# A change to a kernel

A Trainium2 kernel in raw Bass. Each change is traced through the code before it is run; then its result is given, and at the end why.

## The inputs

The reference program's inputs, by name, type and shape:

~~~text
x: float32 [4, 256, 256]
ctx_2048: float32 [4, 256, 256]
mask_Bx1xS2_ff0: float32 [4, 1, 256]
mask_BxSxS2_ff0: float32 [4, 256, 256]
L0_attn_Wq: float32 [256, 3072]
L0_attn_Wkv_a: float32 [256, 128]
L0_attn_kv_norm_w: float32 [64]
L0_attn_Wkv_b: float32 [64, 4096]
L0_attn_Wo: float32 [2048, 256]
L0_ffn_W: float32 [256, 256]
L0_ffn_gate_w: float32 [8, 256]
L0_ffn_A: float32 [8, 16, 256]
L0_ffn_B: float32 [8, 256, 16]
L1_attn_Wq: float32 [256, 2048]
L1_attn_Wk: float32 [256, 128]
L1_attn_Wv: float32 [256, 128]
L1_attn_Wo: float32 [2048, 256]
L1_xattn_Wq: float32 [256, 256]
L1_xattn_bq: float32 [256]
L1_xattn_Wkv: float32 [256, 512]
L1_xattn_bkv: float32 [512]
L1_xattn_Wp: float32 [256, 256]
L1_xattn_bp: float32 [256]
L1_ffn_lut: float32 [16]
L1_ffn_gate_idx: int32 [688, 256]
L1_ffn_up_idx: int32 [688, 256]
L1_ffn_down_idx: int32 [256, 688]
L2_attn_pre_norm_w: float32 [256]
L2_attn_w_a: float32 [256, 256]
L2_attn_w_i: float32 [256, 256]
L2_attn_w_v: float32 [256, 256]
L2_attn_out_proj_w: float32 [256, 256]
L2_attn_decay_bias: float32 [256]
L2_attn_ffn_norm_w: float32 [256]
L2_attn_w_gate_up: float32 [256, 2048]
L2_attn_w_down: float32 [1024, 256]
L2_xattn_w: float32 [256]
L2_xattn_u: float32 [256]
L2_ffn_gate_w: float32 [1024, 256]
L2_ffn_gate_b: float32 [1024]
L2_ffn_val_w: float32 [1024, 256]
L2_ffn_val_b: float32 [1024]
L2_ffn_out_w: float32 [256, 1024]
L2_ffn_out_b: float32 [256]
L3_attn_w_qkv: float32 [256, 768]
L3_attn_b_qkv: float32 [768]
L3_attn_w_out: float32 [256, 256]
L3_attn_b_out: float32 [256]
L3_xattn_wq: float32 [256, 256]
L3_xattn_bq: float32 [256]
L3_xattn_wk: float32 [256, 256]
L3_xattn_bk: float32 [256]
L3_xattn_wv: float32 [256, 256]
L3_xattn_bv: float32 [256]
L3_xattn_wo: float32 [256, 256]
L3_xattn_bo: float32 [256]
L3_ffn_W1: float32 [7, 256, 256]
L3_ffn_Wg: float32 [7, 256, 256]
L3_ffn_W2: float32 [7, 256, 256]
L3_ffn_Ws1: float32 [256, 256]
L3_ffn_Wsg: float32 [256, 256]
L3_ffn_Ws2: float32 [256, 256]
L3_ffn_gate_w: float32 [256, 7]
L3_ffn_gate_b: float32 [7]
L3_ffn_biases: float32 [7]
~~~

## The kernel

This version passes the check below. Parts that the changes do not touch are left out, as marked.

~~~python
import math
import numpy as np
import concourse.bass as bass
from concourse import mybir
from concourse.alu_op_type import AluOpType as ALU
ACT = mybir.ActivationFunctionType
AX = mybir.AxisListType
F32 = mybir.dt.float32
BF16 = mybir.dt.bfloat16
F16 = mybir.dt.float16
I16 = mybir.dt.int16
I32 = mybir.dt.int32
U32 = mybir.dt.uint32
P = 128
NB, S, D = 4, 256, 256
TB = S // P
# ... lines 17 to 19 left out
H = 16
# ... lines 21 to 28 left out
HD = D // H
# ... lines 30 to 37 left out
HG, GROUPS = 4, H // 4
UNITS = GROUPS * NB * 2
# ... lines 40 to 43 left out
    def up(self, *key):
        self.n += self.step
        if key:
            self.at[key] = self.n
        return self.sem, self.step
# ... lines 49 to 52 left out
def emit(programs, meet):
    asked = {p: next(p) for p in programs}
    while asked:
        moved = False
        for p in list(asked):
            while p in asked and asked[p] is not MEET and tuple(asked[p][1:]) in asked[p][0].at:
# ... lines 59 to 64 left out
        if asked and all(x is MEET for x in asked.values()):
# ... lines 66 to 72 left out
        if not moved:
            raise RuntimeError(str([(p.__name__, x if x is MEET else (x[0].sem.name, x[1:])) for p, x in asked.items()]))
# ... lines 75 to 88 left out
    def take(self, cols, dt=F32):
        words = cols if dt in (F32, I32, U32) else -(-cols // 2)
        r = self.region[:, self.at:self.at + words]
        self.at += words
        assert self.at <= self.region.shape[1], (self.at, self.region.shape)
        return r if dt == F32 else r.bitcast(dt)
# ... lines 95 to 98 left out
def build(nc, d, out):
# ... lines 100 to 106 left out
    banks = [Bank(x[:, c * 512:(c + 1) * 512]) for x in pair for c in range(2)] + [Bank(x) for x in rest_]
# ... lines 108 to 136 left out
    def views(n):
        ar = Cut(arena_a if n in (0, 3, 6, 9, 11) else arena_b)
        if n == 0:
            W["wkva"], W["knw"], W["rope_c"], W["rope_s"] = ar.take(KH * 128), ar.take(LORA), ar.take(TB * HR), ar.take(TB * HR)
            W["wq0"], W["wfo"], W["tri"], W["otb0"] = ar.take(KH * H * 128), ar.take(8 * D), ar.take(P, BF16), ar.take(1024)
            tmp = Cut(arena_b)
            W["wkb"], W["wqn"], W["wvb"], W["wo0"] = tmp.take(H * LORA), tmp.take(H * D), tmp.take(H * LORA), tmp.take(H * D)
# ... lines 144 to 163 left out
        if n == 9:
            W["wqkv9"], W["bqkv9"], W["wo9"], W["bo9"] = ar.take(KH * 3 * D), ar.take(3 * D), ar.take(GROUPS * D), ar.take(D)
# ... lines 166 to 182 left out
    def load(n):
        up = loaded[n].up if n in loaded else None
        if n == 0:
# ... lines 186 to 189 left out
            sp.dma_start(W["wq0"].rearrange("p (g k c) -> p g k c", g=GROUPS, k=KH)[:, :, :, 256:512],
                         d["L0_wrope"].rearrange("p (g k c) -> p g k c", g=GROUPS, k=KH)).then_inc(*up())
# ... lines 192 to 248 left out
    ts, vs, as_, gs = signal("tensor_steps"), signal("vector_steps"), signal("scalar_steps"), signal("gpsimd_steps")
# ... lines 250 to 256 left out
    def rsqrt(dst, src, tmp):
        v.wait_ge(*vs.now())
        v.tensor_scalar(dst.bitcast(I32), src.bitcast(I32), -0.5, float(0x5F3759DF), ALU.mult, ALU.add).then_inc(*vs.up())
        for _ in range(3):
            v.wait_ge(*vs.now())
            v.scalar_tensor_tensor(tmp, dst, -0.5, dst, ALU.mult, ALU.mult).then_inc(*vs.up())
            v.wait_ge(*vs.now())
            v.tensor_tensor(tmp, tmp, src, ALU.mult).then_inc(*vs.up())
            v.wait_ge(*vs.now())
            v.scalar_tensor_tensor(dst, tmp, 1.5, dst, ALU.add, ALU.mult).then_inc(*vs.up())
# ... lines 267 to 285 left out
    def norm_scalar(s, nf, bank_of=None):
        nm = tiny[:, 0:8]
        a.wait_ge(*(yield vs, s, "scale"))
        for b in range(NB):
            i = 2 * b + 1
            a.activation(nf[:, i * D:(i + 1) * D], x[:, i * D:(i + 1) * D], ACT.Identity,
                         scale=rs[:, i:i + 1], bias=nm[:, i:i + 1]).then_inc(*normed_a.up(s, b))
            if bank_of and b % 2:
                a.wait_ge(*(yield turned, s, b))
                a.copy(*copied_t(b, banks[bank_of(b)].f)).then_inc(*xt_a.up(s, b))
# ... lines 296 to 319 left out
        for _ in range(n):
# ... lines 321 to 352 left out
    def some(steps, n):
        for _ in range(n):
            answer = None
            while True:
# ... lines 357 to 360 left out
                if asks is None:
# ... lines 362 to 364 left out
    q_in_psum, q_t_v, q_t_a = signal("q_turned"), signal("q_t_by_vector"), signal("q_t_by_scalar")
    scored, neg_max, exped = signal("scores"), signal("negated_maxima"), signal("exponentials")
    p_in_psum, p_t_v, p_t_a = signal("probabilities_turned"), signal("probabilities_t_by_vector"), signal("probabilities_t_by_scalar")
    mixed, normed_o = signal("values_mixed"), signal("heads_normed")
    o_in_psum, o_t_v, o_t_a = signal("heads_turned"), signal("heads_t_by_vector"), signal("heads_t_by_scalar")
    out_made, out_added = signal("output_products"), signal("outputs_added")
    SCORE_BANKS = [banks[2], banks[3], banks[7]]
    class Attention:
        def __init__(self, s, dt, dv, scale, causal, outs=None, q_cols=0, depth=2):
# ... lines 374 to 379 left out
            self.oc = [w.take(TB * HG * dv) for _ in range(2)] if outs is None else outs
# ... lines 381 to 393 left out
    def mix_tensor(A, n, v_of):
        _, b, p, m = unit(n)
# ... lines 396 to 403 left out
        ins.then_inc(*mixed.up(A.s, n))
    def mix_vector(A, n, o4):
        _, b, p, m = unit(n)
# ... lines 407 to 412 left out
        v.wait_ge(*(yield mixed, A.s, n))
# ... lines 414 to 425 left out
    def probability_turns_vector(A, n):
        c = len(A.blocks) * P
        v.wait_ge(*(yield p_in_psum, A.s, n, 0))
        if n >= 2:
            v.wait_ge(*(yield mixed, A.s, n - 2))
        v.tensor_copy(A.pt[2 * n % 4][:, 0:c], banks[4].f[:, 0:c]).then_inc(*p_t_v.up(A.s, n))
    def probability_turns_scalar(A, n):
        c = len(A.blocks) * P
        a.wait_ge(*(yield p_in_psum, A.s, n, 1))
        if n >= 2:
            a.wait_ge(*(yield mixed, A.s, n - 2))
        a.copy(A.pt[(2 * n + 1) % 4][:, 0:c], banks[5].f[:, 0:c]).then_inc(*p_t_a.up(A.s, n))
# ... lines 438 to 455 left out
    def exponentials_scalar(A, n, src_of=score_bank):
        k = n % 2
        for hh in range(2):
# ... lines 459 to 464 left out
            for i in range(TB):
                c = slice(A.ko[i], A.ko[i] + A.kw[i])
                ins = a.activation(e[:, c], src[:, c], ACT.Exp, bias=A.mx[k][:, 2 * hh + i:2 * hh + i + 1], scale=A.scale,
# ... lines 468 to 470 left out
    def sums_vector(A, n):
        v.wait_ge(*(yield exped, A.s, n, 1))
        if n >= 2:
            v.wait_ge(*(yield shared, A.s, n - 2, 1))
        v.reciprocal(A.rl[n % 2], A.ls[n % 2]).then_inc(*vs.up(A.s, "sums", n))
# ... lines 476 to 491 left out
    def heads_tensor(A, n, moves):
        t.wait_ge(*(yield p_t_v, A.s, n))
        t.wait_ge(*(yield p_t_a, A.s, n))
        if n:
            t.wait_ge(*(yield o_t_v, A.s, n - 1))
        for out_, lhs_t, rhs, first, last in moves:
            ins = t.matmul(out_, lhs_t, rhs, start=first, stop=last)
        ins.then_inc(*mixed.up(A.s, n))
    def heads_vector(A, n, dst, src):
        v.wait_ge(*(yield mixed, A.s, n))
        if n >= 4:
            v.wait_ge(*(yield out_made, A.s, n // 2 - 2))
        v.tensor_copy(dst, src).then_inc(*o_t_v.up(A.s, n))
    def heads_product_tensor(A, m, blocks, weight):
# ... lines 506 to 508 left out
        t.wait_ge(*(yield o_t_v, A.s, 2 * m + 1))
        for i in range(TB):
            ins = products(t, y.f[:, i * D:(i + 1) * D], [(o[:, i * P:(i + 1) * P], weight(m // 4, j)) for j, o in enumerate(blocks)])
        ins.then_inc(*out_made.up(A.s, m))
    def heads_product_vector(A, m):
        b = m % 4
        v.wait_ge(*(yield out_made, A.s, m))
# ... lines 516 to 518 left out
    def l0_attention():
# ... lines 520 to 523 left out
        qb = [c2.take(TB * HG * P) for _ in range(2)]
# ... lines 525 to 530 left out
        wq = W["wq0"].rearrange("p (g k c) -> p g k c", g=GROUPS, k=KH)
        A = Attention(s, F32, LORA, (NOPE + ROPE) ** -0.5, True, outs=(), q_cols=512, depth=3)
        ot = [[W["otb0"][:, (2 * i + p) * S:(2 * i + p + 1) * S] for p in range(2)] for i in range(2)]
# ... lines 534 to 541 left out
        def tensor():
# ... lines 543 to 557 left out
            for gg in range(GROUPS):
# ... lines 559 to 562 left out
                for i in range(HG):
                    h = gg * HG + i
# ... lines 565 to 572 left out
                for i in range(HG):
                    h, hh = gg * HG + i, i % 2
# ... lines 575 to 578 left out
            for n in range(UNITS + 8):
# ... lines 580 to 589 left out
                if 0 <= n - 2 < UNITS:
# ... lines 591 to 597 left out
                    turns(t, id_f, [(bank.f[:, (hh * TB + i) * P:(hh * TB + i + 1) * P],
                                     qb[b % 2][:, i * 512 + (2 * p + hh) * P:i * 512 + (2 * p + hh + 1) * P])
                                    for hh in range(2) for i in range(TB)]).then_inc(*q_in_psum.up(s, u))
# ... lines 601 to 614 left out
                if 0 <= n - 8 and n % 2 == 0:
                    m = (n - 8) // 2
                    yield from heads_product_tensor(A, m, ot[m % 2], lambda g_, j: W["wfo"][:, g_ * 512 + j * D:g_ * 512 + (j + 1) * D])
            yield MEET
            yield MEET
        def vector():
# ... lines 621 to 643 left out
            for n in range(UNITS + 8):
                if 0 <= n - 4 < UNITS:
                    yield from sums_vector(A, n - 4)
                if 0 <= n - 6 < UNITS:
                    u = n - 6
                    yield from heads_vector(A, u, ot[u // 2 % 2][u % 2], banks[6].f[:, 0:S])
                if n < UNITS and n % 2 == 0:
                    _, b, _, m = unit(n)
                    q = qb[b % 2].rearrange("p (t h c) -> p t h c", t=TB, h=HG)
                    for i in range(TB):
# ... lines 654 to 657 left out
                        cos, sin = rc[:, i:i + 1, :].broadcast_to([P, HG, HR]), rsn[:, i:i + 1, :].broadcast_to([P, HG, HR])
# ... lines 659 to 664 left out
                if 0 <= n - 2 < UNITS and n % 2:
                    u = n - 2
                    v.wait_ge(*(yield q_in_psum, s, u))
# ... lines 668 to 670 left out
                if 0 <= n - 5 < UNITS:
                    yield from probability_turns_vector(A, n - 5)
# ... lines 673 to 682 left out
        def scalar():
# ... lines 684 to 690 left out
            for b in range(NB):
                a.wait_ge(*(yield ts, s, "kt", b))
                a.copy(kt_[:, b * S:(b + 1) * S], banks[6 + b % 2].f[:, 0:S]).then_inc(*as_.up(s, "kt", b))
            for gg in range(GROUPS):
                a.wait_ge(*(yield ts, s, "wq", gg))
                a.copy(wq[:, gg, :, 0:256], banks[gg % 2].f.rearrange("p (k c) -> p k c", k=KH)).then_inc(*as_.up(s, "wq", gg))
                a.wait_ge(*(yield ts, s, "wo", gg))
                a.copy(W["wfo"][:, gg * 512:(gg + 1) * 512], banks[2 + gg % 2].f).then_inc(*as_.up(s, "wo", gg))
            yield MEET
            for n in range(UNITS + 8):
                if n < UNITS and n % 2 == 0:
                    _, b, _, m = unit(n)
                    q = qb[b % 2].rearrange("p (t h c) -> p t h c", t=TB, h=HG)
                    for i in range(TB):
                        a.wait_ge(*(yield q_made, s, m, i))
                        if m >= 2 and i == 0:
                            a.wait_ge(*(yield q_in_psum, s, 2 * (m - 2) + 1))
                        a.copy(q[:, i, :, 0:LORA], A.bank01["q", m, i].f[:, 0:256].rearrange("p (h c) -> p h c", c=LORA)).then_inc(*q_lora.up(s, m, i))
                if 0 <= n - 2 < UNITS and n % 2 == 0:
                    u = n - 2
                    a.wait_ge(*(yield q_in_psum, s, u))
                    if u >= 2:
                        a.wait_ge(*(yield scored, s, u - 2, 1))
                    a.copy(A.qt[u % 2], A.bank01["qt", u].f).then_inc(*q_t_a.up(s, u))
                if 0 <= n - 5 < UNITS:
                    yield from probability_turns_scalar(A, n - 5)
# ... lines 717 to 720 left out
        def gpsimd():
# ... lines 722 to 735 left out
            for n in range(UNITS + 8):
                if n < UNITS and n % 2 == 0:
                    _, b, _, m = unit(n)
                    q = qb[b % 2].rearrange("p (t h c) -> p t h c", t=TB, h=HG)
# ... lines 740 to 782 left out
    def l0_cross():
# ... lines 784 to 799 left out
        def vector():
# ... lines 801 to 810 left out
            v.wait_ge(*(yield gs, s, "bias"))
# ... lines 812 to 817 left out
        def scalar():
            yield from norm_scalar(s, nf)
            for b in range(NB):
                a.wait_ge(*(yield turned, s, b))
                a.copy(xqt.rearrange("p (k c) -> p k c", k=KH)[:, :, b * S:(b + 1) * S],
                       banks[b].h[:, 0:KH * S].rearrange("p (k c) -> p k c", k=KH)).then_inc(*xt_a.up(s, b))
            yield MEET
        def gpsimd():
# ... lines 826 to 830 left out
            g.tensor_tensor(x3, x3, W["bias1"].rearrange("p (b o c) -> p b o c", b=NB, o=1).broadcast_to([P, NB, TB, D]),
                            ALU.add).then_inc(*gs.up(s, "bias"))
# ... lines 833 to 847 left out
    def gates_vector(G_, s):
# ... lines 849 to 865 left out
        if G_.biases is not None:
# ... lines 867 to 896 left out
    def l0_ffn():
# ... lines 898 to 954 left out
        def scalar():
            yield from norm_scalar(s, nf, low)
            yield from gates_scalar(G_, s)
            for b in range(NB):
# ... lines 959 to 961 left out
                a.copy(hwt[b % 2], banks[b % 2].f[:, 0:TB * P]).then_inc(*as_.up(s, "hwt", b))
# ... lines 963 to 969 left out
    def l1_attention():
# ... lines 971 to 974 left out
        qb = [c2.take(TB * HG * HD1) for _ in range(2)]
        A = Attention(s, F32, HD1, HD1 ** -0.5, False, outs=(), depth=3)
        ot = [[big_a[:, (4 * i + h) * S:(4 * i + h + 1) * S] for h in range(HG)] for i in range(2)]
# ... lines 978 to 984 left out
        def tensor():
# ... lines 986 to 999 left out
            for n in range(UNITS + 6):
                if 0 <= n - 4 < UNITS:
                    yield from heads_tensor(A, n - 4, head_moves(n - 4))
                if n < UNITS and n % 2 == 0:
                    gg, b, _, m = unit(n)
                    for hp in range(HG // 2):
# ... lines 1006 to 1027 left out
                if 0 <= n - 6 and n % 2 == 0:
                    m = (n - 6) // 2
                    yield from heads_product_tensor(A, m, ot[m % 2], lambda g_, j: W["wo3"][:, g_ * 1024 + j * D:g_ * 1024 + (j + 1) * D])
            yield MEET
            yield MEET
        def vector():
# ... lines 1034 to 1039 left out
            for n in range(UNITS + 6):
                if 0 <= n - 2 < UNITS:
                    yield from sums_vector(A, n - 2)
# ... lines 1043 to 1045 left out
                if 0 <= n - 3 < UNITS:
                    yield from probability_turns_vector(A, n - 3)
# ... lines 1048 to 1057 left out
        def scalar():
            yield from norm_scalar(s, nf, low)
            for b in range(NB):
                a.wait_ge(*(yield ts, s, "k", b))
                a.copy(kt[:, b * S:(b + 1) * S], banks[6 + b % 2].f[:, 0:S]).then_inc(*as_.up(s, "k", b))
            yield MEET
            for n in range(UNITS + 6):
                if n < UNITS and n % 2 == 0:
                    _, b, _, m = unit(n)
                    for hp in range(HG // 2):
# ... lines 1068 to 1070 left out
                        a.copy(qb[b % 2][:, hp * 512:(hp + 1) * 512], A.bank01["q", m, hp].f).then_inc(*q_lora.up(s, m, hp))
                if 0 <= n - 3 < UNITS:
                    yield from probability_turns_scalar(A, n - 3)
# ... lines 1074 to 1097 left out
    def l1_cross():
# ... lines 1099 to 1122 left out
        def heads(r):
            return r.rearrange("p (h c) -> p h c", c=HD)
        def each(r):
            return bcast(r.rearrange("p (h o) -> p h o", o=1), HD)
# ... lines 1127 to 1132 left out
        def tensor():
# ... lines 1134 to 1169 left out
            for n in range(N + 7):
# ... lines 1171 to 1180 left out
                if 0 <= n - 7 < N:
# ... lines 1182 to 1186 left out
                    products(t, banks[6 + h % 2].f[:, i * HD:(i + 1) * HD],
                             [(pt[u % 6][:, j * P:(j + 1) * P], vi[:, h * HD + j * D:h * HD + j * D + HD]) for j in range(NT)]).then_inc(*mixed.up(s, u))
# ... lines 1189 to 1192 left out
        def vector():
            yield from norm_vector(s, nf, high)
            v.wait_ge(*(yield loaded[4], "all"))
            for b in range(NB):
                for which in range(2):
                    dst, bank, bias = ((kv if which else qv)[b % 2], banks[2 * which + b % 2], W["bk4" if which else "bq4"])
# ... lines 1199 to 1201 left out
                    v.tensor_tensor(dst.rearrange("p (t c) -> p t c", t=TB), bank.f.rearrange("p (t c) -> p t c", t=TB),
                                    bias.rearrange("p (o c) -> p o c", o=1).broadcast_to([P, TB, D]), ALU.add).then_inc(*vs.up(s, "kv" if which else "q", b))
                    s1 = sc[2 + b % 2][:, 32:64] if which else sq[:, b * 32:(b + 1) * 32]
                    r1 = sc[which * 2 + b % 2][:, 0:32]
                    f = 1.0 if which else HD ** -0.5
# ... lines 1207 to 1246 left out
            for n in range(N + 8):
# ... lines 1248 to 1254 left out
                if 0 <= n - 7 < N and at(n - 7)[1] == NT - 1:
# ... lines 1256 to 1263 left out
                    v.wait_ge(*(yield mixed, s, n - 7))
                    v.tensor_tensor(oc.rearrange("p (i f) -> p i f", i=NT)[:, :, h * HD:(h + 1) * HD],
                                    banks[6 + h % 2].f[:, 0:NT * HD].rearrange("p (i f) -> p i f", i=NT), each(r_), ALU.mult).then_inc(*normed_o.up(s, h))
# ... lines 1267 to 1271 left out
        def scalar():
            yield from norm_scalar(s, nf, high)
            a.wait_ge(*(yield loaded[4], "all"))
            for k in range(KH):
                for c in range(2):
                    a.wait_ge(*(yield ts, s, "v", k, c))
                    a.activation(vtf[:, k * 1024 + c * 512:k * 1024 + (c + 1) * 512], banks[2 * k + c].f, ACT.Identity,
                                 bias=W["bv4"][:, k:k + 1]).then_inc(*as_.up(s, "v", k, c))
            a.wait_ge(*(yield gs, s, "zeros"))
            for b in range(NB):
                for n in range(3):
# ... lines 1283 to 1286 left out
                    for i in range(TB):
                        a.copy(slots4(kx, b * TB + i)[:, :, :, n, :], pairs(kt_[b % 2] if n else kv[b % 2], i)).then_inc(*as_.up())
# ... lines 1289 to 1291 left out
            a.copy(svb, banks[4].f[:, 0:D]).then_inc(*as_.up(s, "svb"))
            for k in range(KH):
                for c in range(2):
                    z = 2 * k + c
                    a.wait_ge(*(yield ts, s, "vi", z))
                    a.copy(vi.rearrange("p (i f) -> p i f", i=NT)[:, c * 4:c * 4 + 4, k * P:(k + 1) * P],
                           banks[4 + (k + c) % 2].h[:, 0:512].rearrange("p (i f) -> p i f", i=4)).then_inc(*as_.up(s, "vi", z))
            yield MEET
            for n in range(N):
# ... lines 1301 to 1305 left out
                a.activation(eb[n % 4], wide[n % 3], ACT.Exp, bias=mx[:, z:z + 1], scale=sq[:, h + i * 16:h + i * 16 + 1],
# ... lines 1307 to 1311 left out
        def gpsimd():
# ... lines 1313 to 1317 left out
            for b in range(NB):
                g.wait_ge(*(yield vs, s, "clipped", 0, b))
                for i in range(TB):
                    g.tensor_scalar(slots4(qx, b * TB + i), pairs(qv[b % 2], i).rearrange("p r e (o c) -> p r e o c", o=1).broadcast_to([P, H // 2, 2, 4, HD]),
# ... lines 1322 to 1344 left out
        def sync():
            yield MEET
            turn_pair(0)
            for n in range(N):
# ... lines 1349 to 1354 left out
                if n >= 6:
                    sp.wait_ge(*(yield mixed, s, n - 6))
# ... lines 1357 to 1363 left out
    def output_of_all_tensor(O):
        for b in range(NB + 1):
            if b:
# ... lines 1367 to 1369 left out
                for i in range(TB):
                    t.wait_ge(*(yield (o_t_a if i else o_t_v), O.s, c))
                    ins = products(t, banks[2 + c % 2].f[:, i * D:(i + 1) * D],
                                   [(O.bufs[(2 * c + i) % 4][:, j * P:(j + 1) * P], O.weight(j)) for j in range(KH)])
                ins.then_inc(*out_made.up(O.s, c))
            if b < NB:
                o = O.outs[:, b * CB:(b + 1) * CB]
                if O.scale is not None:
                    t.wait_ge(*(yield vs, O.s, "scaled", b))
                for i in range(TB):
                    if b:
                        t.wait_ge(*(yield (o_t_a if i else o_t_v), O.s, b - 1))
                    turns(t, id_f, [(banks[i].f[:, j * P:(j + 1) * P], o[:, i * D + j * P:i * D + (j + 1) * P]) for j in range(KH)]).then_inc(*o_in_psum.up(O.s, b, i))
    def output_of_all_vector(O):
        for b in range(NB + 1):
            if b:
                v.wait_ge(*(yield out_made, O.s, b - 1))
                finish(O.s, b - 1, banks[2 + (b - 1) % 2].f)
            if b < NB:
                if O.scale is not None:
# ... lines 1390 to 1392 left out
                if b >= 2:
                    v.wait_ge(*(yield out_made, O.s, b - 2))
                v.tensor_copy(O.bufs[2 * b % 4][:, 0:D], banks[0].f[:, 0:D]).then_inc(*o_t_v.up(O.s, b))
    def output_of_all_scalar(O):
        for b in range(NB):
            a.wait_ge(*(yield o_in_psum, O.s, b, 1))
            if b >= 2:
                a.wait_ge(*(yield out_made, O.s, b - 2))
            a.copy(O.bufs[(2 * b + 1) % 4][:, 0:D], banks[1].f[:, 0:D]).then_inc(*o_t_a.up(O.s, b))
# ... lines 1402 to 1469 left out
    def gated_scalar(F):
        for n in range(NT + 1):
# ... lines 1472 to 1477 left out
            if 0 <= n - 1 < NT:
# ... lines 1479 to 1482 left out
                for dst, src in hidden_turned(F, i, 1):
                    ins = a.copy(dst, src)
# ... lines 1485 to 1511 left out
    def l2_attention():
# ... lines 1513 to 1529 left out
        def scaled_turn_scalar(part, b):
            a.wait_ge(*(yield turned, s, part, b))
            a.copy(*copied_t(b, banks[6 + b % 2].f)).then_inc(*xt_a.up(s, part, b))
# ... lines 1533 to 1568 left out
        def vector():
            v.wait_ge(*(yield loaded[6], "all"))
            v.tensor_scalar(ndb, W["db6"], -1.0, None, ALU.mult).then_inc(*vs.up(s, "bias"))
# ... lines 1572 to 1640 left out
        def scalar():
# ... lines 1642 to 1644 left out
            a.wait_ge(*(yield vs, s, "bias"))
            for b in range(NB):
                z = buf[b][0]
                a.wait_ge(*(yield ts, s, "aiv", b, 0))
                for k2 in range(KH):
                    ins = a.activation(z[:, k2 * S:(k2 + 1) * S], banks[b % 2].f[:, k2 * S:(k2 + 1) * S], ACT.Exp, scale=-1.0, bias=ndb[:, k2:k2 + 1])
# ... lines 1651 to 1653 left out
            for b in range(NB):
# ... lines 1655 to 1657 left out
                a.activation(z, z, ACT.Ln, bias=1.0).then_inc(*as_.up(s, "ln", b))
# ... lines 1659 to 1704 left out
    def l2_cross():
# ... lines 1706 to 1786 left out
        def scalar():
            yield from norm_scalar(s, nf, low)
            for n in range(NB + 1):
# ... lines 1790 to 1797 left out
                if n < NB:
# ... lines 1799 to 1807 left out
                    for k in range(KH):
                        a.activation(seg(e1)[:, k], seg(e1)[:, k], ACT.Exp, bias=W["wu7"][:, KH + k:KH + k + 1]).then_inc(*as_.up(s, "e1", b, k))
# ... lines 1810 to 1844 left out
    def quantise(dst, src, inv, tmp, hi=127.0):
        v.tensor_scalar(tmp, src, inv, MAGIC, ALU.mult, ALU.add).then_inc(*vs.up())
        v.wait_ge(*vs.now())
        return v.tensor_scalar(dst, tmp, MAGIC, hi, ALU.subtract, ALU.min)
# ... lines 1849 to 1866 left out
    def integers_scalar(s, dst_t):
        for b in range(NB):
            a.wait_ge(*(yield turned, s, b))
            a.copy(dst_t.rearrange("p (k c) -> p k c", k=KH)[:, :, b * S:(b + 1) * S],
                   banks[b % 2].h[:, 0:KH * S].rearrange("p (k c) -> p k c", k=KH)).then_inc(*xt_a.up(s, b))
    def ternary_vector(s, n, dst, src, cols, gm, tmp):
# ... lines 1873 to 1878 left out
        v.tensor_scalar(tmp, src, gm[:, 1:2], MAGIC, ALU.mult, ALU.add).then_inc(*vs.up())
        v.wait_ge(*vs.now())
        v.tensor_scalar(tmp, tmp, MAGIC, 1.0, ALU.subtract, ALU.min).then_inc(*vs.up())
        v.wait_ge(*vs.now())
        v.tensor_scalar(dst, tmp, -1.0, None, ALU.max).then_inc(*vs.up(s, "weights", n))
    rounded_ = signal("hidden_rounded")
    def l2_ffn():
# ... lines 1886 to 1976 left out
                    v.tensor_scalar(do_[:, i:i + 1], do_[:, i:i + 1], 1e-5, 1.0 / 127.0, ALU.max, ALU.mult).then_inc(*vs.up())
                    v.wait_ge(*vs.now())
                    v.reciprocal(io[:, i:i + 1], do_[:, i:i + 1]).then_inc(*vs.up(s, "inverse", i))
                    v.wait_ge(*vs.now())
                    v.tensor_scalar(do_[:, i:i + 1], do_[:, i:i + 1], gam[:, 4:5], None, ALU.mult).then_inc(*vs.up())
                if 0 <= n - 2 < NT:
                    i = n - 2
                    v.wait_ge(*(yield rounded_, s, i))
                    if i >= 3:
                        v.wait_ge(*(yield h_in_psum, s, i - 3, 1))
                    v.tensor_scalar(hq[i % 3], rnd[i % 2], MAGIC, 127.0, ALU.subtract, ALU.min).then_inc(*vs.up(s, "hidden", i))
                if 0 <= n - 4 < NT and (n - 4) % TB == TB - 1:
                    b = (n - 4) // TB
                    y = banks[6 + b % 2]
                    v.wait_ge(*(yield gs, s, "x"))
                    v.wait_ge(*(yield down_made, s, n - 4))
                    v.wait_ge(*vs.now())
                    for i in range(b * TB, (b + 1) * TB):
                        xs = x[:, i * D:(i + 1) * D]
                        v.scalar_tensor_tensor(xs, y.f[:, i % TB * D:(i % TB + 1) * D], do_[:, i:i + 1], xs, ALU.mult, ALU.add).then_inc(*added.up(s, b, i % TB))
                    v.wait_ge(*added.now())
                    statistics(b)
            yield MEET
        def scalar():
            yield from norm_scalar(s, nf)
            yield from integers_scalar(s, xqt)
            for n in range(NT + 3):
                if n < NT:
                    a.wait_ge(*(yield hid_up, s, n, 0, 1))
                    a.activation(ga[n % 3], ga[n % 3], ACT.Silu).then_inc(*silued.up(s, n))
                if 0 <= n - 3 < NT:
                    i = n - 3
                    a.wait_ge(*(yield h_in_psum, s, i, 1))
                    if i >= 2:
                        a.wait_ge(*(yield down_made, s, i - 2))
                    a.copy(tw[(2 * i + 1) % 4], banks[5].h[:, 0:512]).then_inc(*h_t_a.up(s, i))
            yield MEET
        def gpsimd():
            g.wait_ge(*(yield normed_v, s, NB - 1))
            g.wait_ge(*(yield normed_a, s, NB - 1))
            g.wait_ge(*(yield loaded[8], "all"))
            g.tensor_tensor(x8, x8, rows8(W["bo8"]), ALU.add).then_inc(*gs.up(s, "x"))
            for n in range(NT + 1):
                if n < NT:
                    g.wait_ge(*(yield silued, s, n))
                    g.wait_ge(*(yield hid_up, s, n, 1, 1))
                    g.tensor_tensor(ga[n % 3], ga[n % 3], va[n % 2], ALU.mult).then_inc(*gated_.up(s, n))
                if n:
                    i = n - 1
                    g.wait_ge(*gated_.now())
                    g.wait_ge(*(yield vs, s, "inverse", i))
                    if i >= 2:
                        g.wait_ge(*(yield vs, s, "hidden", i - 2))
                    g.tensor_scalar(rnd[i % 2], ga[i % 3], io[:, i:i + 1], MAGIC, ALU.mult, ALU.add).then_inc(*rounded_.up(s, i))
            yield MEET
        def sync():
            load(9)
            yield MEET
        return tensor, vector, scalar, gpsimd, sync
    Q_SLOTS = ((0, 3), (3, 6), (6, 8))
    K_SLOTS = ((0, 3, 6), (1, 4, 7), (2, 5))
    part_a, part_v, rest_of = signal("query_parts"), signal("key_parts"), signal("part_rests")
    masked = signal("scores_masked")
    class Narrow:
        def __init__(self, A, s_, qx, kx, tmp, outs):
            self.A, self.s_, self.qx, self.kx, self.tmp = A, s_, qx, kx, tmp
            self.outs = outs.rearrange("p (b t c) -> p b t c", b=NB, t=TB)
        def place(self, n):
# ... lines 2045 to 2051 stand in the diff
        return r.rearrange("p t (h c) -> p t h c", h=HG)
    def slots(r):
        return r.rearrange("p (t h s c) -> p t h s c", t=TB, h=HG, s=8)
    def parts_vector(N, m, n):
        cur, k5 = N.current(m, n), slots(N.kx[m % 2])
        if n:
            v.wait_ge(*(yield rest_of, N.A.s, m, n - 1))
        ks = K_SLOTS[n]
        for i in range(TB):
            src = cur[:, i, 64:128].rearrange("p (h o c) -> p h o c", h=HG, o=1)
            ins = v.tensor_copy(k5[:, i, :, ks[0]:ks[-1] + 1:3, :], src.broadcast_to([P, HG, len(ks), HD]))
        ins.then_inc(*part_v.up(N.A.s, m, n))
    def parts_scalar(N, m, n):
        cur, q5 = N.current(m, n), slots(N.qx[m % 2])
        if n:
            a.wait_ge(*(yield rest_of, N.A.s, m, n - 1))
        lo, hi = Q_SLOTS[n]
        for i in range(TB):
            src = cur[:, i, 0:64].rearrange("p (h o c) -> p h o c", h=HG, o=1)
            ins = a.copy(q5[:, i, :, lo:hi, :], src.broadcast_to([P, HG, hi - lo, HD]))
        ins.then_inc(*part_a.up(N.A.s, m, n))
    def parts_gpsimd(N, m, n):
        cur, t3 = N.current(m, n), N.current(m, 1)
        q5, k5 = slots(N.qx[m % 2]), slots(N.kx[m % 2])
        g.wait_ge(*(yield part_a, N.A.s, m, n))
        g.tensor_tensor(by_head(t3[:, :, 0:64]), by_head(cur[:, :, 0:64]), q5[:, :, :, Q_SLOTS[n][0], :], ALU.subtract)
        g.wait_ge(*(yield part_v, N.A.s, m, n))
        g.tensor_tensor(by_head(t3[:, :, 64:128]), by_head(cur[:, :, 64:128]), k5[:, :, :, K_SLOTS[n][0], :], ALU.subtract).then_inc(*rest_of.up(N.A.s, m, n))
    def narrow_turns_tensor(N, u):
        A = N.A
        _, b, p, m = unit(u)
        bank, empty = A.next_bank(("qt", u), (q_t_v if u % 2 else q_t_a, A.s, u))
        t.wait_ge(*(yield part_a, A.s, m, 2))
        t.wait_ge(*(yield part_v, A.s, m, 2))
        if empty:
            t.wait_ge(*(yield empty))
        turns(t, id_b, [(bank.h[:, z * 512 + (hh * TB + i) * P:z * 512 + (hh * TB + i + 1) * P],
                         x_[m % 2][:, (i * HG + 2 * p + hh) * P:(i * HG + 2 * p + hh + 1) * P])
                        for z, x_ in enumerate((N.qx, N.kx)) for hh in range(2) for i in range(TB)]).then_inc(*q_in_psum.up(A.s, u))
    def narrow_turned(N, u):
        return N.A.qt[u % 2], N.A.bank01["qt", u].h
    def narrow_scores_tensor(N, u, empties, mask_tile=None):
        A = N.A
        qt = A.qt[u % 2]
        t.wait_ge(*(yield (q_t_v if u % 2 else q_t_a), A.s, u))
        for hh in range(2):
            if free := score_bank_free(A, u, hh, empties):
                t.wait_ge(*(yield free))
            for i in range(TB):
                o = score_bank(u, hh)[:, i * S:(i + 1) * S]
                lq, kk = qt[:, (hh * TB + i) * P:(hh * TB + i + 1) * P], qt[:, 512 + hh * S:512 + (hh + 1) * S]
                if mask_tile is not None and i == 0:
                    t.matmul(o[:, 0:P], lq, kk[:, 0:P], start=True, stop=True)
                    ins = t.matmul(o[:, P:], *mask_tile, start=True, stop=True)
                else:
                    ins = t.matmul(o, lq, kk, start=True, stop=True)
            ins.then_inc(*scored.up(A.s, u, hh))
    def narrow_tensor(N, project, empties, mask_tile=None):
        for n in range(UNITS + 6):
            if 0 <= n - 3 < UNITS:
                yield from narrow_turns_tensor(N, n - 3)
            if 0 <= n - 4 < UNITS:
                yield from narrow_scores_tensor(N, n - 4, empties, mask_tile)
            if n < UNITS and n % 2 == 0:
                yield from project(n // 2)
            if 0 <= n - 6 < UNITS:
                yield from mix_tensor(N.A, n - 6, N.value)
            if 0 <= n - 5 < UNITS:
                yield from probability_turns_tensor(N.A, n - 5)
    def narrow_vector(N, project, maxima):
        A = N.A
        for n in range(UNITS + 6):
            if 0 <= n - 3 < UNITS and n % 2 == 0:
                u = n - 3
                v.wait_ge(*(yield q_in_psum, A.s, u))
                if u >= 2:
                    v.wait_ge(*(yield scored, A.s, u - 2, 1))
                v.tensor_copy(*narrow_turned(N, u)).then_inc(*q_t_v.up(A.s, u))
            if 0 <= n - 4 < UNITS:
                yield from maxima(n - 4)
            if 0 <= n - 1 < UNITS and n % 2 == 0:
                yield from parts_vector(N, n // 2 - 1, 2)
            if n < UNITS and n % 2 == 0:
                yield from project(n // 2)
                yield from parts_vector(N, n // 2, 0)
            if n < UNITS and n % 2:
                yield from parts_vector(N, n // 2, 1)
            if 0 <= n - 6 < UNITS:
                yield from mix_vector(A, n - 6, N.place(n - 6))
            if 0 <= n - 5 < UNITS:
                yield from probability_turns_vector(A, n - 5)
    def narrow_scalar(N, projected, src_of):
        A = N.A
        for n in range(UNITS + 6):
            if 0 <= n - 3 < UNITS and n % 2:
                u = n - 3
                a.wait_ge(*(yield q_in_psum, A.s, u))
                if u >= 2:
                    a.wait_ge(*(yield scored, A.s, u - 2, 1))
                a.copy(*narrow_turned(N, u)).then_inc(*q_t_a.up(A.s, u))
            if 0 <= n - 1 < UNITS and n % 2 == 0:
                yield from parts_scalar(N, n // 2 - 1, 2)
            if n < UNITS and n % 2 == 0:
                a.wait_ge(*(yield projected, A.s, "qkv", n // 2))
                yield from parts_scalar(N, n // 2, 0)
            if n < UNITS and n % 2:
                yield from parts_scalar(N, n // 2, 1)
            if 0 <= n - 5 < UNITS:
                yield from probability_turns_scalar(A, n - 5)
            if 0 <= n - 4 < UNITS:
                yield from exponentials_scalar(A, n - 4, src_of)
    def qkv_free(A, m):
        if m >= 2:
            v.wait_ge(*(yield q_in_psum, A.s, 2 * (m - 2) + 1))
        if m >= 4:
            v.wait_ge(*(yield mixed, A.s, 2 * (m - 4) + 1))
    def l3_attention():
        s = "l3a"
        nf = big_a[:, 0:NB * CB]
# ... lines 2171 to 2180 stand in the diff
        MASKED = -10000.0 * HD ** 0.5
# ... lines 2182 to 2188 stand in the diff
            return m // GROUPS, m % GROUPS
        def qkv_tensor(m):
            b, gg = batch_and_group(m)
            bank, empty = A.next_bank(("q", m), (vs, s, "values", m))
            if empty:
                t.wait_ge(*(yield empty))
            for i in range(TB):
                ins = products(t, bank.f[:, i * 192:(i + 1) * 192],
                               [(lhs(xt, b * TB + i, k), W["wqkv9"][:, gg * 384 + k * 192:gg * 384 + (k + 1) * 192]) for k in range(KH)])
            ins.then_inc(*q_made.up(s, m))
# ... lines 2199 to 2237 stand in the diff
            ins.then_inc(*out_made.up(s, b))
        def out_vector(b):
# ... lines 2240 to 2246 stand in the diff
                m, bank = A.mx[u % 2][:, 2 * hh:2 * hh + 2], score_bank(u, hh)
                v.wait_ge(*(yield scored, s, u, hh))
                if u >= 2:
                    v.wait_ge(*(yield exped, s, u - 2, 1))
                v.copy_predicated(bank.rearrange("p (t k) -> p t k", k=P)[:, 0:4:3, :], of_tiles(later_i), of_tiles(neg)).then_inc(*vs.up())
                v.wait_ge(*vs.now())
                v.tensor_reduce(m, bank.rearrange("p (t k) -> p t k", t=TB), AX.X, ALU.max).then_inc(*vs.up())
                v.wait_ge(*vs.now())
                v.tensor_scalar(m, m, -A.scale, None, ALU.mult).then_inc(*neg_max.up(s, u, hh))
        def tensor():
            yield from norm_tensor(s, nf, low)
# ... lines 2258 to 2275 stand in the diff
            v.tensor_copy(later_i, later).then_inc(*vs.up())
            yield from norm_vector(s, nf, low)
# ... lines 2278 to 2295 stand in the diff
                    yield from qkv_vector(n // 2)
                    v.wait_ge(*vs.now())
# ... lines 2298 to 2305 stand in the diff
        def scalar():
# ... lines 2307 to 2318 stand in the diff
                    a.wait_ge(*(yield vs, s, "qkv", n // 2))
# ... lines 2320 to 2327 stand in the diff
        def gpsimd():
            l3 = of_tiles(later)
            g.memset(neg, MASKED).then_inc(*gs.up())
            g.memset(later, 0.0).then_inc(*gs.up())
            g.wait_ge(*gs.now())
            g.affine_select(out=l3, in_=l3, pattern=[[0, TB], [-1, P]], compare_op=ALU.is_ge,
                            fill=1.0, base=0, channel_multiplier=1).then_inc(*gs.up(s, "later"))
            g.memset(fill_l, 100.0 / P).then_inc(*gs.up())
            g.memset(fill_r, MASKED / 100.0).then_inc(*gs.up())
            for r in vs_:
                g.memset(r, 0.0).then_inc(*gs.up())
            g.wait_ge(*(yield normed_v, s, NB - 1))
            g.wait_ge(*(yield normed_a, s, NB - 1))
            g.wait_ge(*(yield loaded[9], "all"))
            g.tensor_tensor(x8, x8, rows8(W["bo9"]), ALU.add).then_inc(*gs.up())
            yield MEET
            for n in range(LAST):
                if 0 <= n - 5 < UNITS:
                    yield from shares_gpsimd(A, n - 5)
                if n < UNITS:
                    yield from parts_gpsimd(N, n // 2, n % 2)
            yield MEET
        def sync():
            load(10)
            yield from meetings(2)
        return tensor, vector, scalar, gpsimd, sync
    def l3_cross():
        s, so = "l3x", "l3x_out"
        nf = big_a[:, 0:NB * CB]
        xq = big_b[:, 0:1024].bitcast(BF16)
        xqt = xt.bitcast(BF16)[:, 0:NB * CB]
        c = Cut(big_a, NB * CB)
        qx, kx = [c.take(1024, BF16) for _ in range(2)], [c.take(1024, BF16) for _ in range(2)]
        c = Cut(big_b, 1024)
        s_ = [c.take(TB * 192) for _ in range(NB)]
        tmp = [c.take(TB * 128) for _ in range(2)]
        dg, tq = c.take(D), c.take(D)
        outs = nf
        dq, iv = tiny[:, 48:56], tiny[:, 56:64]
        wqt, swb = [W["wq10t"], W["wo10t"]], [W["sw10a"], W["sw10b"]]
        b4 = W["b10"][:, 0:4 * 192].rearrange("p (g c) -> p g c", g=4)[:, :, 0:64]
        bo = W["b10"][:, 4 * 192:]
        A = Attention(s, BF16, HD, 1.0, False, outs=(), q_cols=1024)
        N = Narrow(A, s_, qx, kx, tmp, outs)
        SCALE = (1.0 / 127.0, 1e-8, ALU.mult, ALU.max)
        def of_tiles(r):
            return r.rearrange("p (t c) -> p t c", t=TB)
        def bias(gg, lo, hi):
            return W["b10"][:, gg * 192 + lo:gg * 192 + hi].rearrange("p (o c) -> p o c", o=1).broadcast_to([P, TB, hi - lo])
        def project_tensor(m):
            gg, b = m // 4, m % 4
            bank, empty = A.next_bank(("q", m), (vs, s, "keys", m))
            if empty:
                t.wait_ge(*(yield empty))
            for i in range(TB):
                products(t, bank.f[:, i * 192:i * 192 + 64],
                         [(lhs(xqt, b * TB + i, k), wqt[0][:, gg * 64 + k * D:gg * 64 + k * D + 64]) for k in range(KH)])
                ins = products(t, bank.f[:, i * 192 + 64:(i + 1) * 192],
                               [(lhs(ctx_t, b * TB + i, k), W["wkv10"][:, gg * 256 + k * 128:gg * 256 + (k + 1) * 128]) for k in range(KH)])
            ins.then_inc(*q_made.up(s, m))
        def project_vector(m):
            gg, b = m // 4, m % 4
            v.wait_ge(*(yield q_made, s, m))
            s3, p3 = of_tiles(s_[b]), of_tiles(A.bank01["q", m].f[:, 0:384])
            yield from qkv_free(A, m)
            for i in range(TB):
                v.scalar_tensor_tensor(s3[:, i, 0:64], p3[:, i, 0:64], dq[:, b * TB + i:b * TB + i + 1],
                                       swb[0][:, gg * 64:gg * 64 + 64], ALU.mult, ALU.mult).then_inc(*vs.up(s, "queries", m, i))
            v.tensor_tensor(s3[:, :, 64:192], p3[:, :, 64:192], bias(gg, 64, 192), ALU.add).then_inc(*vs.up(s, "keys", m))
# ... lines 2397 to 2430 left out
        def vector():
# ... lines 2432 to 2449 left out
            v.tensor_scalar(b4, b4, HD ** -0.5, None, ALU.mult).then_inc(*vs.up())
# ... lines 2451 to 2470 left out
        def scalar():
            for n in range(2):
                a.wait_ge(*(yield ts, s, "scales", n))
                a.activation(swb[n], banks[2 + n].f[:, 0:D], ACT.Copy, scale=1.0 if n else HD ** -0.5).then_inc(*as_.up())
                a.wait_ge(*(yield ts, s, "weights", n))
                a.copy(wqt[n], banks[4 + n].h[:, 0:512]).then_inc(*as_.up())
# ... lines 2477 to 2484 left out
        def gpsimd():
            yield MEET
            for n in range(UNITS):
                m = n // 2
                if n % 2 == 0:
                    s3 = of_tiles(s_[m % 4])
                    g.wait_ge(*(yield vs, s, "queries", m, TB - 1))
                    g.tensor_tensor(s3[:, :, 0:64], s3[:, :, 0:64], bias(m // 4, 0, 64), ALU.add).then_inc(*gs.up(s, "qkv", m))
# ... lines 2493 to 2495 left out
            for b in range(NB):
                x3 = of_tiles(x_of(b))
# ... lines 2498 to 2503 left out
    def l3_ffn():
# ... lines 2505 to 2577 left out
        def scalar():
# ... lines 2579 to 2581 left out
            for n in range(EU + 2):
# ... lines 2583 to 2588 left out
                if 0 <= n - 2 < EU and n % 2:
# ... lines 2590 to 2593 left out
                    a.copy(ht[u % 4], banks[5].f).then_inc(*h_t_a.up(s, u))
# ... lines 2595 to 2658 left out
def layouts(i):
# ... lines 2660 to 2714 left out
    wo = i["L3_attn_w_out"].reshape(4, 4, HD, D)
# ... lines 2716 to 2718 left out
    r["L3x_b"] = np.concatenate([qkv_by_group(np.concatenate([i[f"L3_xattn_b{c}"] for c in "qkv"]), 3), i["L3_xattn_bo"]])
# ... lines 2720 to 2741 left out
~~~

## The check

Each version is built for the chip and then run in the instruction-level simulator with its race detector on. The run must end, and the outputs must be finite and agree with the reference within bounds. A version can fail by a data race, a semaphore race, a deadlock, NaN or inf, wrong values, a read of memory that it has not written, or a refusal by the build. The simulator fills memory that was never written with NaN and refuses most reads of bytes that still belong to an earlier tile. The race detector takes semaphore waits and drains, with what follows from them, as order. Queue order serves between TensorE's matmuls and transposes, except in the row-tile case below; on another engine it does not order a compute instruction's write after an earlier compute instruction's read, whatever the distance. It also counts as data races, when nothing orders them, two engines on one PSUM bank and 32-partition quadrant, reads included; two matmuls from different row tiles of one tiling mode into one bank and quadrant; and two Pool instructions in which different Q7 cores both read or both write the same 16 partitions, the cores being counted from each operand's start partition. A wait on an engine's compute instruction covers its earlier compute instructions. Most reads of SBUF or PSUM bytes last written under another tensor's name are refused, padding included.

## Change 1, to the kernel above

~~~diff
--- before.py
+++ after.py
@@ -2045,7 +2045,7 @@
             gg, b, p, _ = unit(n)
             return self.outs[:, b, :, gg * 64 + p * 32:gg * 64 + p * 32 + 32].rearrange("p t (h c) -> p h t c", h=2)
         def current(self, m, n):
-            return (self.tmp[m % 2] if n else self.s_[m % 4]).rearrange("p (t c) -> p t c", t=TB)
+            return (self.tmp[m % 2] if n else self.s_[m % len(self.s_)]).rearrange("p (t c) -> p t c", t=TB)
         def value(self, b, i, j):
             return self.s_[b][:, j * 192 + 128 + i * HD:j * 192 + 128 + (i + 1) * HD]
     def by_head(r):
@@ -2171,10 +2171,10 @@
         c = Cut(big_a, NB * CB)
         qx, kx = [c.take(1024, BF16) for _ in range(2)], [c.take(1024, BF16) for _ in range(2)]
         c = Cut(big_b)
-        s_ = [c.take(TB * 128) for _ in range(4)]
+        s_ = [c.take(TB * 128) for _ in range(2)]
         tmp = [c.take(TB * 128) for _ in range(2)]
         HS = 32
-        vs_ = [c.take(TB * HG * HS) for _ in range(4)]
+        vs_ = [c.take(TB * HG * HS) for _ in range(6)]
         c = Cut(arena_a, 4096)
         neg, later, later_i = c.take(2 * P), c.take(2 * P), c.take(2 * P, I32)
         fill_l, fill_r = c.take(P, BF16), c.take(P, BF16)
@@ -2182,7 +2182,7 @@
         A = Attention(s, BF16, HD, HD ** -0.5, False, outs=(), q_cols=1024, depth=3)
         N = Narrow(A, s_, qx, kx, tmp, nf)
         ot = [big_a[:, i * GROUPS * S:(i + 1) * GROUPS * S] for i in range(2)]
-        LAST = UNITS + 9
+        LAST = UNITS + 10
         def of_tiles(r):
             return r.rearrange("p (t c) -> p t c", t=TB)
         def batch_and_group(m):
@@ -2199,39 +2199,44 @@
         def qkv_vector(m):
             b, gg = batch_and_group(m)
             v.wait_ge(*(yield q_made, s, m))
-            yield from qkv_free(A, m)
+            if m >= 2:
+                v.wait_ge(*(yield q_in_psum, s, 2 * (m - 2) + 1))
+            if m >= 6:
+                v.wait_ge(*(yield mixed, s, 2 * (m - 6) + 1))
             bias = W["bqkv9"][:, gg * 192:(gg + 1) * 192].rearrange("p (o c) -> p o c", o=1).broadcast_to([P, TB, 192])
             made = of_tiles(A.bank01["q", m].f[:, 0:384])
-            v.tensor_tensor(of_tiles(s_[m % 4]), made[:, :, 0:128], bias[:, :, 0:128], ALU.add).then_inc(*vs.up(s, "qkv", m))
-            v.tensor_tensor(vs_[m % 4].rearrange("p (t h c) -> p t h c", t=TB, h=HG)[:, :, :, 0:HD],
+            v.tensor_tensor(of_tiles(s_[m % 2]), made[:, :, 0:128], bias[:, :, 0:128], ALU.add).then_inc(*vs.up(s, "qkv", m))
+            v.tensor_tensor(vs_[m % 6].rearrange("p (t h c) -> p t h c", t=TB, h=HG)[:, :, :, 0:HD],
                             by_head(made[:, :, 128:192]), by_head(bias[:, :, 128:192]), ALU.add).then_inc(*vs.up(s, "values", m))
+        def heads_of(m):
+            return banks[6].f[:, (m % 2) * S:(m % 2 + 1) * S]
         def head_moves(n):
             m = n // 2
             for j in range(TB):
                 for hh in range(2):
                     h = 2 * (n % 2) + hh
-                    yield (banks[6].f[h * HS:(h + 1) * HS, 0:S], vs_[m % 4][:, (j * HG + h) * HS:(j * HG + h + 1) * HS],
+                    yield (heads_of(m)[h * HS:(h + 1) * HS, :], vs_[m % 6][:, (j * HG + h) * HS:(j * HG + h + 1) * HS],
                            A.pt[(2 * n + hh) % 4][:, j * S:(j + 1) * S], j == 0, j == TB - 1)
         def heads_tensor_of_pair(n):
             m = n // 2
             t.wait_ge(*(yield p_t_v, s, n))
             t.wait_ge(*(yield p_t_a, s, n))
-            if n % 2 == 0 and m:
-                t.wait_ge(*(yield o_t_v, s, m - 1))
+            if n % 2 == 0 and m >= 2:
+                t.wait_ge(*(yield o_t_a, s, m - 2))
             for out_, lhs_t, rhs, first, last in head_moves(n):
                 ins = t.matmul(out_, lhs_t, rhs, start=first, stop=last)
             ins.then_inc(*mixed.up(s, n))
         def heads_copied(m):
             b, gg = batch_and_group(m)
-            v.wait_ge(*(yield mixed, s, 2 * m + 1))
+            a.wait_ge(*(yield mixed, s, 2 * m + 1))
             if gg == 0 and b >= 2:
-                v.wait_ge(*(yield out_made, s, b - 2))
-            v.tensor_copy(ot[b % 2][:, gg * S:(gg + 1) * S], banks[6].f[:, 0:S]).then_inc(*o_t_v.up(s, m))
+                a.wait_ge(*(yield out_made, s, b - 2))
+            a.copy(ot[b % 2][:, gg * S:(gg + 1) * S], heads_of(m)).then_inc(*o_t_a.up(s, m))
         def out_tensor(b):
             y, empty = A.next_bank(("y", b), (added, s, b))
             if empty:
                 t.wait_ge(*(yield empty))
-            t.wait_ge(*(yield o_t_v, s, GROUPS * b + GROUPS - 1))
+            t.wait_ge(*(yield o_t_a, s, GROUPS * b + GROUPS - 1))
             for i in range(TB):
                 ins = products(t, y.f[:, i * D:(i + 1) * D], [(ot[b % 2][:, gg * S + i * P:gg * S + (i + 1) * P], W["wo9"][:, gg * D:(gg + 1) * D])
                                                               for gg in range(GROUPS)])
@@ -2240,7 +2245,7 @@
             v.wait_ge(*(yield out_made, s, b))
             finish(s, b, A.bank01["y", b].f)
         def batch_at(n):
-            u = n - 9
+            u = n - 10
             return u // 8 if u >= 0 and u % 8 == 7 else None
         def masked_maxima(u):
             for hh in range(2):
@@ -2258,18 +2263,18 @@
             yield MEET
             t.wait_ge(*(yield loaded[9], "all"))
             for n in range(LAST):
-                if 0 <= n - 7 < UNITS:
-                    yield from heads_tensor_of_pair(n - 7)
                 if 0 <= n - 3 < UNITS:
                     yield from narrow_turns_tensor(N, n - 3)
                 if 0 <= n - 4 < UNITS:
                     yield from narrow_scores_tensor(N, n - 4, exped, (fill_l, fill_r))
+                if 0 <= n - 8 < UNITS:
+                    yield from heads_tensor_of_pair(n - 8)
                 if n < UNITS and n % 2 == 0:
                     yield from qkv_tensor(n // 2)
+                if batch_at(n) is not None:
+                    yield from out_tensor(batch_at(n))
                 if 0 <= n - 6 < UNITS:
                     yield from share_turns_tensor(A, n - 6)
-                if batch_at(n) is not None:
-                    yield from out_tensor(batch_at(n))
             yield MEET
         def vector():
             v.wait_ge(*(yield gs, s, "later"))
@@ -2278,18 +2283,18 @@
             yield MEET
             v.wait_ge(*(yield loaded[9], "all"))
             for n in range(LAST):
-                if 0 <= n - 5 < UNITS:
-                    yield from sums_vector(A, n - 5)
+                if 0 <= n - 7 < UNITS:
+                    yield from probability_turns_vector(A, n - 7)
                 if 0 <= n - 3 < UNITS and n % 2 == 0:
                     u = n - 3
                     v.wait_ge(*(yield q_in_psum, s, u))
                     if u >= 2:
                         v.wait_ge(*(yield scored, s, u - 2, 1))
                     v.tensor_copy(*narrow_turned(N, u)).then_inc(*q_t_v.up(s, u))
-                if 0 <= n - 7 < UNITS and n % 2 == 0:
-                    yield from heads_copied((n - 7) // 2)
                 if 0 <= n - 4 < UNITS:
                     yield from masked_maxima(n - 4)
+                if 0 <= n - 5 < UNITS:
+                    yield from sums_vector(A, n - 5)
                 if 0 <= n - 1 < UNITS and n % 2 == 0:
                     yield from parts_vector(N, n // 2 - 1, 2)
                 if n < UNITS and n % 2 == 0:
@@ -2298,8 +2303,6 @@
                     yield from parts_vector(N, n // 2, 0)
                 if n < UNITS and n % 2:
                     yield from parts_vector(N, n // 2, 1)
-                if 0 <= n - 6 < UNITS:
-                    yield from probability_turns_vector(A, n - 6)
                 if batch_at(n) is not None:
                     yield from out_vector(batch_at(n))
             yield MEET
@@ -2307,12 +2310,16 @@
             yield from norm_scalar(s, nf, low)
             yield MEET
             for n in range(LAST):
+                if 0 <= n - 7 < UNITS:
+                    yield from probability_turns_scalar(A, n - 7)
                 if 0 <= n - 3 < UNITS and n % 2:
                     u = n - 3
                     a.wait_ge(*(yield q_in_psum, s, u))
                     if u >= 2:
                         a.wait_ge(*(yield scored, s, u - 2, 1))
                     a.copy(*narrow_turned(N, u)).then_inc(*q_t_a.up(s, u))
+                if 0 <= n - 9 < UNITS and n % 2 == 0:
+                    yield from heads_copied((n - 9) // 2)
                 if 0 <= n - 1 < UNITS and n % 2 == 0:
                     yield from parts_scalar(N, n // 2 - 1, 2)
                 if n < UNITS and n % 2 == 0:
@@ -2320,8 +2327,6 @@
                     yield from parts_scalar(N, n // 2, 0)
                 if n < UNITS and n % 2:
                     yield from parts_scalar(N, n // 2, 1)
-                if 0 <= n - 6 < UNITS:
-                    yield from probability_turns_scalar(A, n - 6)
                 if 0 <= n - 4 < UNITS:
                     yield from exponentials_scalar(A, n - 4)
             yield MEET
~~~

### Trace

1. Hunks in order.
- `current`: index `m % 4` becomes `m % len(self.s_)`. It affects `l3_attention` (2 buffers now) and `l3_cross` (`NB` = 4).
- `s_` goes from 4 to 2 buffers and `vs_` from 4 to 6, both in `big_b`.
- `LAST` becomes `UNITS + 10` = 42, with `UNITS` = 4·4·2 = 32.
- `qkv_vector`: inline waits on `q_in_psum` 2(m−2)+1 and `mixed` 2(m−6)+1; new moduli.
- `heads_of(m)`: `banks[6]` is split into two column halves of 256 fp32 by `m % 2`.
- `heads_tensor_of_pair`: the wait `o_t_v, m-1` becomes `o_t_a, m-2`.
- `heads_copied` moves from VectorE to ScalarE and raises `o_t_a`; `out_tensor` waits on it.
- `batch_at`: `n - 10`.
- TensorE loop: heads at n−8, placed after scores; `out_tensor` before `share_turns_tensor`.
- VectorE loop: probability copy at n−7 at the top, sums after maxima, `heads_copied` removed.
- ScalarE loop: probability copy at n−7 at the top, `heads_copied((n-9)//2)` at even n.

2. Space and `current`. `big_b` before: 4·256 + 2·256 + 4·256 = 2560 words. After: 2·256 + 2·256 + 6·256 = 2560 words, so the `take` assert sees the same total. In `l3_cross`, `len(self.s_)` is 4 and the index is unchanged. `for r in vs_: g.memset(r, 0.0)` zeroes all six buffers before the `MEET`, so the padding columns HD..HS that the matmul reads are written.

3. Is `s_[m % 2]` overwritten while step m−2 still reads it? Its readers are `parts_vector` and `parts_scalar` at n = 0 and `parts_gpsimd(N, m-2, 0)`. The write waits on `q_in_psum, 2(m-2)+1`. That turn waits on `part_a` and `part_v` (m−2, 2), which come after parts (m−2, 0) on their engines and wait on `rest_of` (m−2, 1), which covers GpSimd's (m−2, 0). All three readers precede the write through that chain.

4. `vs_[m % 6]`. The last reader of the slot is heads unit 2(m−6)+1, and the write waits on exactly `mixed, 2*(m-6)+1`. For m = 6, VectorE at n = 12 needs `mixed` 1, issued by TensorE at n = 9. For m = 15 at n = 30 it needs `mixed` 19, issued at n = 27. The read side: `p_t_v` n is raised at VectorE step n+7, later than "values" n//2, and a wait covers earlier instructions of that engine.

5. Trip counts. Heads run n = 8..39, probability copies n = 7..38. `heads_copied` runs at even n with 0 ≤ n−9 < 32: n = 10 gives m = 0, n = 12 gives m = 1, n = 40 gives (31)//2 = 15, so m is copied at n = 2m+10. `batch_at` fires at n = 17, 25, 33, 41 for b = 0..3, and 41 < 42. `out_tensor(0)` at n = 17 needs `o_t_a` 3 from ScalarE n = 16; `out_tensor(3)` at 41 needs `o_t_a` 15 from n = 40. Every unit is covered.

6. Can the reordering close a cycle? Heads u at TensorE step u+8 wait on `p_t_v`, `p_t_a` u from step u+7, which wait on `p_in_psum` u from TensorE step u+6 and `mixed` u−2, also step u+6. Heads 2m at step 2m+8 wait on `o_t_a` m−2 from ScalarE step 2m+6. `heads_copied(m)` at step 2m+10 waits on `mixed` 2m+1 from TensorE step 2m+9. For gg = 0, b = 2, m = 8, ScalarE step 26 waits on `out_made` 0 from step 17. These waits all point to earlier steps. The bodies of `share_turns_tensor`, `shares_gpsimd` and `next_bank` are left out, so their waits are not traced; a share turn u at the end of TensorE step u+6 can wait on copies u−1 at the top of step u+6 without a printed cycle.

7. `ot[b % 2]`. The write waits on `out_made` b−2 at gg = 0, and later gg follow that wait on ScalarE. `out_tensor` waits on `o_t_a` 4b+3, which covers the four copies of batch b. An fp32 PSUM read by `a.copy` into SBUF is legal for ScalarE, so for `ot` this hunk is ordered and legal.

8. Bank 6: geometry. `banks[6].f` is a bank of 512 fp32 columns; `heads_of(0)` is columns 0..255 and `heads_of(1)` columns 256..511 of the same bank. Unit n writes partitions h·32..h·32+31 with h = 2(n%2)+hh: even units write quadrants 0 and 1, odd units quadrants 2 and 3. `a.copy(..., heads_of(m))` reads all 128 partitions, so all four quadrants.

9. Written-bits in bank 6. Each head's group is j = 0 with `start=True`, then j = 1, and the other hh sits in another quadrant. A `start=True` for m+1 clears bits, not data, over the bank and its quadrant, when m's groups are already complete in TensorE order. The values of m survive for the copy.

10. Bank 6: is the ScalarE read of m ordered against the TensorE write of m+1? The Trainium skill, "PSUM — Partial Sum Buffer", states that two engines on the same bank and quadrant collide even at disjoint columns, and that guarding goes by bank and quadrant, not by address. First trip: copy m = 0 at ScalarE step 10 waits on `mixed` 1. Heads unit 2 (m = 1, TensorE step 10) writes columns 256..511, quadrants 0 and 1. Its waits are `p_t_v` 2 and `p_t_a` 2, and `n % 2 == 0 and m >= 2` is false, so there is no `o_t_a` wait. `p_t_a` 2 is raised at the top of ScalarE step 9, before the copy of step 10. `p_t_v` 2 comes from VectorE step 9, which cannot depend on ScalarE step 10's copy: nothing waits on `o_t_a` 0 before TensorE step 12.

11. Indirect order at TensorE step 10, before the heads. `narrow_turns_tensor(7)` waits on parts (3, 2) from step 8. `narrow_scores_tensor(6)` waits on `q_t_a` 6, raised at ScalarE step 9, and on an `exped` bank release; the latest exponential that exists before scores 6 is unit 5, at ScalarE step 9. None follows the step-10 copy. In the other direction, the copy waits only on `mixed` 1, and ScalarE's earlier waits in step 10 are `p_in_psum` 3 (TensorE step 9) and `mixed` 1. Neither instruction is ordered after the other. The removed wait `o_t_v, m - 1` was the line that kept the next writer out of the bank. The same gap repeats: copy 7 at step 24 against unit 16, which waits only on `o_t_a` 6, and copy 14 at step 38 against unit 30. Copy 15 has no later writer in the loop.

12. Weighing. Space, slots, counts and the printed waits close. The fault is the unordered pair on `banks[6]`, quadrants 0 and 1: ScalarE reading columns 0..255 and TensorE writing columns 256..511, first at step 10. The check counts two engines on one bank and quadrant as a data race, and the missing order holds on every schedule. The left-out helpers could add a cycle or a wait that orders the pair, and no printed line shows either. The run is expected to fail with a PSUM bank race.

Verdict before the run: it fails with a data race (chance of passing: 4 in 100).

### Result

The version failed with a data race.

~~~text
PsumBankConflict: PSUM bank conflict (core 0): PE WRITE(bank6) and the earlier Activation READ(bank6) both use PSUM bank 6, partitions 0-31, and nothing orders them: the earlier instruction is Activation instruction #869 and engine PE is only synchronized with Activation instructions through #865.
Prior Instruction I-14468 : ACT TensorCopy wait:S[values_mixed]>=194 out=[dt.float32@big_a_set:[[4096, 128], [1, 256]]] in=[dt.float32@bank6_set:[[512, 128], [1, 256]]]  update:S[heads_t_by_scalar]++1
Current Instruction I-14489 :  PE Matmult wait:S[probabilities_t_by_scalar]>=67 out=[dt.float32@bank6_set+256:[[512, 32], [1, 256]]] in=[dt.float32@work_set+4096:[[6272, 128], [1, 256]], dt.float32@big_b_set+1280:[[4096, 128], [1, 32]]] start_tensor_calc=True stop_tensor_calc=False tile_size=(128, 32) tile_position=(0, 0) 
~~~

## Trying a fix

Step 10 already found this: the PE write at `bank6_set+256` is unit 2, the Activation read at `bank6_set` is copy 0, #869; PE is synchronized only through #865. Before each even unit, TensorE must wait for copy m − 1, because column halves still share one bank.

~~~diff
--- before.py
+++ after.py
@@ -2222,6 +2222,6 @@
             t.wait_ge(*(yield p_t_v, s, n))
             t.wait_ge(*(yield p_t_a, s, n))
-            if n % 2 == 0 and m >= 2:
-                t.wait_ge(*(yield o_t_a, s, m - 2))
+            if n % 2 == 0 and m:
+                t.wait_ge(*(yield o_t_a, s, m - 1))
             for out_, lhs_t, rhs, first, last in head_moves(n):
                 ins = t.matmul(out_, lhs_t, rhs, start=first, stop=last)
~~~

Heads unit 2m at TensorE step 2m+8 now follow copy m−1, at ScalarE step 2m+8. That copy and the probability copy ahead of it need TensorE only through step 2m+7, so no printed wait closes a cycle. Odd units follow in queue order, and the last copy has no later writer. No count or space total moves. The left-out share and bank helpers, or a second fault hidden behind the first, remain the small risk. Chance of passing: 88 in 100.

The patched version passed the check.

The run confirms that `t.wait_ge(*(yield o_t_a, s, m - 1))` closes the race and that no second fault hid behind it; the patched version was not run on a chip. The patch cures the fault. It gives up the overlap that the split sought: the copy of pair m − 1 must end before pair m starts, so the two halves in `heads_of` no longer let these two overlap.

## Why change 1 failed

The rule comes from the Trainium skill, "PSUM — Partial Sum Buffer": two engines on one bank and quadrant collide even at disjoint columns. Before the change, the wait on `o_t_v, s, m - 1` under `n % 2 == 0 and m` kept pair m out of `banks[6]` until the copy of pair m − 1 had ended. On a chip the fault shows when the two accesses overlap in time: that page reports `PSUM_COLLISION` and wrong data for colliding reads.

The trace in hindsight. Steps 8 and 10 decided it and hold. Steps 6 and 11 rested partly on the left-out `share_turns_tensor`, `shares_gpsimd`, `next_bank` and `score_bank_free`. The result settles step 11: no hidden wait orders the pair. The patched version keeps the `s_` and `vs_` counts, `LAST` and the reordered loops, and it runs to the end, which supports steps 2 to 7 in the simulator. It also runs the split bank to the end with right values, but there each copy ends before the next pair's `start=True`, so step 9's point that values survive that clearing until the copy is not put to the test.

To carry over. When a change double-buffers a PSUM result by splitting one bank into column halves and relaxes the TensorE wait from m−1 to m−2, check whether the reader of one half and the writer of the other share bank and quadrant; disjoint columns within one bank and quadrant give no independence between engines.
